# A change to a kernel

A Trainium2 kernel in raw Bass. Each change is traced through the code before it is run; then its result is given, and at the end why.

## The inputs

From the reference program:

~~~python
kernel_name = 'mk_xattn_ffn_d2_seqx_r4_b1fe95'
~~~

The reference program's inputs, by name, type and shape:

~~~text
x: float32 [4, 512, 256]
ctx_1024: float32 [4, 1024, 256]
mask_BxS2_bk0: bool [4, 1024]
L0_xattn_ln_x_g: float32 [256]
L0_xattn_ln_x_b: float32 [256]
L0_xattn_ln_l_g: float32 [256]
L0_xattn_ln_l_b: float32 [256]
L0_xattn_q_gamma: float32 [64]
L0_xattn_k_gamma: float32 [64]
L0_xattn_W_q: float32 [256, 256]
L0_xattn_W_kv: float32 [256, 512]
L0_xattn_W_out: float32 [256, 256]
L0_xattn_b_out: float32 [256]
L0_ffn_gate_w: float32 [16, 256]
L0_ffn_w_gate: float32 [16, 256, 128]
L0_ffn_w_up: float32 [16, 256, 128]
L0_ffn_w_down: float32 [16, 128, 256]
L0_ffn_ws_gate: float32 [256, 128]
L0_ffn_ws_up: float32 [256, 128]
L0_ffn_ws_down: float32 [128, 256]
L1_ffn_ln1_weight: float32 [256]
L1_ffn_ln1_bias: float32 [256]
L1_ffn_ln2_weight: float32 [256]
L1_ffn_ln2_bias: float32 [256]
L1_ffn_qkv_weight: float32 [384, 256]
L1_ffn_proj_weight: float32 [256, 256]
L1_ffn_router_weight: float32 [16, 256]
L1_ffn_moe_w1: float32 [16, 512, 256]
L1_ffn_moe_w2: float32 [16, 256, 512]
~~~

## The kernel

This version passes the check below. Parts that the changes do not touch are left out, as marked.

~~~python
from contextlib import ExitStack
import numpy as np
import concourse.bass as bass
from concourse import mybir
F32 = mybir.dt.float32
F32R = mybir.dt.float32r
F16 = mybir.dt.float16
I32 = mybir.dt.int32
U32 = mybir.dt.uint32
U8 = mybir.dt.uint8
ALU = mybir.AluOpType
ACT = mybir.ActivationFunctionType
AX = mybir.AxisListType
P = 128
B, S, D = 4, 512, 256
KC = D // P
TB = S // P
NT = B * TB
# ... lines 19 to 24 left out
E = 16
# ... lines 26 to 28 left out
NSLOT0 = (2 * NT * P + E * (P - 1)) // P
# ... lines 30 to 40 left out
ROWS = {"b_out": (0, D), "ln2_w": (D, D), "ln2_b": (2 * D, D), "gamma_q": (3 * D, DH0), "gamma_k": (3 * D + DH0, DH0)}
NROW = 3 * D + 2 * DH0
NSTEP = NT + 10
# ... lines 44 to 47 left out
def bc(ap, axis, n):
    a = ap.unsqueeze(axis)
    shape = list(a.shape)
    shape[axis] = n
    return a.broadcast_to(shape)
class BankRing:
    def __init__(self, banks, n, unit_done, evacuated):
        self.banks, self.n, self.unit_done, self.evac = banks, n, unit_done, evacuated
# ... lines 56 to 68 left out
    def wait_done(self, eng, key):
        eng.wait_ge(self.unit_done, self.done(key))
    def wait_evacuated(self, eng, key):
        eng.wait_ge(self.evacuated(key), self.unit[key] // self.n + 1)
def build(nc, a, out):
    ctx = ExitStack()
    with ctx:
        def sb(name, shape, dt=F32):
            return ctx.enter_context(nc.sbuf_tensor(name, shape, dt))
        def sem(name):
            return ctx.enter_context(nc.semaphore(name))
# ... lines 80 to 83 left out
        before = sb("before", [P, P], F16)
        ones16 = sb("ones16", [P, P], F16)
        iota = sb("iota", [P, P])
        token_id = sb("token_id", [P, NT])
# ... lines 88 to 91 left out
        mv = sb("mv", [P, 4, TB, 2])
        st = sb("st", [P, TB, 6])
        rstd = sb("rstd", [P, 4, TB])
        nwt = sb("nwt", [P, 2, 3, 48])
        lnt = sb("lnt", [P, 2, TB])
# ... lines 97 to 114 left out
        rrow = sb("rrow", [P, NT, 2])
        rtile = sb("rtile", [P, NT, 2])
        rowhot = sb("rowhot", [P, NT, 2, P], F16)
        tilehot = sb("tilehot", [P, NT, 2, 48], F16)
# ... lines 119 to 135 left out
        hT = place(at, "hT", [P, KC, NT * P])
# ... lines 137 to 142 left out
        hn = place(at, "hn", [P, 1, TB, D])
# ... lines 144 to 148 left out
        ctx_in = place(at, "ctx_in", [P, 2, TB, D])
        xn = place(at, "xn", [P, 2, TB, D])
# ... lines 151 to 185 left out
        un = place(at, "un", [P, B, D])
        uT = place(at, "uT", [P, KC, B * P])
# ... lines 188 to 191 left out
        dn = place(at, "dn", [P, B, D])
        dT = place(at, "dT", [P, KC, B * P])
        hid = place(at, "hid", [P, 2, B, D])
        l_n = place(at, "l_n", [P, B, D])
        lT = place(at, "lT", [P, KC, B * P])
# ... lines 197 to 221 left out
        y_rows = nc.dram_tensor("y_rows", (NSLOT0 * P, D), F32).ap()
        x_loaded = [sem(f"x_loaded{b}") for b in range(B)]
        ctx_loaded = [sem(f"ctx_loaded{i}") for i in range(2)]
        small_loaded = sem("small_loaded")
        wa_loaded = sem("wa_loaded")
        wb_loaded = sem("wb_loaded")
        consts_made = sem("consts_made")
        dve_step = sem("dve_step")
# ... lines 230 to 236 stand in the diff
        rkey_ready = sem("rkey_ready")
        rq_ready = sem("rq_ready")
        qdup_ready = sem("qdup_ready")
        qhi_ready = sem("qhi_ready")
        exp_consts_ready = sem("exp_consts_ready")
        pv_done = sem("pv_done")
        psums_added = sem("psums_added")
        attn_evacuated = sem("attn_evacuated")
        x_updated = sem("x_updated")
        hn_stored = sem("hn_stored")
        picks_ready = sem("picks_ready")
        rrow_ready = sem("rrow_ready")
        rowhot_ready = sem("rowhot_ready")
        out_stored = sem("out_stored")
# ... lines 251 to 257 stand in the diff
        gathered = [sem(f"gathered{i}") for i in range(NXG)]
        silu_ready = sem("silu_ready")
        y_stored = [sem(f"y_stored{i}") for i in range(3)]
        y_gathered = [sem(f"y_gathered{i}") for i in range(NYG)]
        combined = sem("combined")
        ctx_n_loaded = sem("ctx_n_loaded")
        ctx_t_loaded = sem("ctx_t_loaded")
# ... lines 265 to 271 left out
        l_stored = sem("l_stored")
# ... lines 273 to 283 left out
        ring = BankRing(ring_psum, NRING, unit_done, evacuated)
# ... lines 285 to 287 left out
        def row(name):
            o, n = ROWS[name]
            return rows[:, o:o + n]
# ... lines 291 to 297 left out
        for i in range(NSTEP):
# ... lines 299 to 304 left out
        ln_at = {k: i for i, k in enumerate(ln_order)}
# ... lines 306 to 309 left out
        def add_shared(pool, t):
            ring.wait_evacuated(pool, ("sy", t))
            pool.tensor_tensor(x[:, t, :], x[:, t, :], ysb[:, t % 2, :], ALU.add).then_inc(shared_added, 1)
        block = ctx.enter_context(nc.Block())
        @block.tensor
        def _(pe):
            def transposes(g):
                pe.wait_ge(ln_applied, ln_at[g] + 1)
                for k in range(KC):
                    bank = ring.take(pe, ("xT", g, k))
                    for t in range(TB):
                        last = pe.transpose(bank[:, t * P:(t + 1) * P], xn[:, g % 2, t, k * P:(k + 1) * P], ident[:, :])
                    last.then_inc(unit_done, 1)
            def projections(g):
                for k in range(KC):
                    ring.wait_evacuated(pe, ("xT", g, k))
# ... lines 326 to 395 left out
            def expert_norm_transposes(b):
                pe.wait_ge(ln_applied, ln_at["h", b] + 1)
                for k in range(KC):
                    bank = ring.take(pe, ("hT", b, k))
                    for t in range(TB):
                        last = pe.transpose(bank[:, t * P:(t + 1) * P], hn[:, 0, t, k * P:(k + 1) * P], ident[:, :])
                    last.then_inc(unit_done, 1)
            def router(b):
                for k in range(KC):
                    ring.wait_evacuated(pe, ("hT", b, k))
                bank = ring.take(pe, ("gate", b))
                for t in range(TB):
                    for k in range(KC):
                        last = pe.matmul(bank[:, t * E:(t + 1) * E], hT[:, k, (TB * b + t) * P:(TB * b + t + 1) * P],
# ... lines 410 to 459 left out
            def shared_up(t):
                bank = ring.take(pe, ("sgu", t))
                for k in range(KC):
                    last = pe.matmul(bank[:, 0:2 * M0], hT[:, k, t * P:(t + 1) * P], sh_gu[:, k, :],
# ... lines 464 to 480 left out
                if i >= 2:
                    shared_down(i - 2)
            def slot_sources(key, n):
                bank = ring.take(pe, key)
                for t in range(NT):
                    for k in range(2):
                        last = pe.matmul(bank[:, 0:n], rowhot[:, t, k, :], tilehot[:, t, k, 0:n],
# ... lines 488 to 494 stand in the diff
                pe.wait_ge(gathered[s % NXG], 16 * (s // NXG + 1))
                bank = ring.take(pe, ("xgT", s))
                for k in range(KC):
                    last = pe.transpose(bank[:, k * P:(k + 1) * P], xg[:, s % NXG, k * P:(k + 1) * P], ident[:, :])
                last.then_inc(unit_done, 1)
                expert[s] = pe.value_load(eslot_i[0:1, s:s + 1], min_val=0, max_val=E - 1)
# ... lines 501 to 518 left out
            for i in range(NSLOT0 + 3):
                if i < NSLOT0:
                    slot_turn(i)
                if 1 <= i <= NSLOT0:
                    slot_up(i - 1)
                if 2 <= i <= NSLOT0 + 1:
# ... lines 525 to 527 left out
            def turn_tokens(key, ln_key, src):
                pe.wait_ge(ln_applied, ln_at[ln_key] + 1)
                for k in range(KC):
                    bank = ring.take(pe, key + (k,))
                    for s in range(B):
                        last = pe.transpose(bank[:, s * P:(s + 1) * P], src[:, s, k * P:(k + 1) * P], ident[:, :])
                    last.then_inc(unit_done, 1)
            def context_scores(n):
                c, s = divmod(n, B)
                if s == 0:
                    for k in range(KC):
                        ring.wait_evacuated(pe, ("uT", c, k))
                for half in range(2):
                    bank = ring.take(pe, ("cs", n, half))
                    for k in range(KC):
                        last = pe.matmul(bank, uT[:, k, s * P:(s + 1) * P], ctx_t[:, k, s, half * 512:(half + 1) * 512],
# ... lines 544 to 562 left out
            def project_qkv(c):
                for k in range(KC):
                    ring.wait_evacuated(pe, ("dT", c, k))
                for s in range(B):
                    bank = ring.take(pe, ("qkv", c, s))
                    for k in range(KC):
                        last = pe.matmul(bank[:, 0:QKV], dT[:, k, s * P:(s + 1) * P], qkv_w[:, k, :],
# ... lines 570 to 578 left out
            def project_out(c):
                for k in range(KC):
                    ring.wait_evacuated(pe, ("oT", c, k))
                for i in range(2):
                    bank = ring.take(pe, ("po", c, i))
                    for t in range(2):
                        for k in range(KC):
                            last = pe.matmul(bank[:, t * D:(t + 1) * D], dT[:, k, (2 * i + t) * P:(2 * i + t + 1) * P],
                                             proj_w[:, k, :], start=(k == 0), stop=(k == KC - 1))
                    last.then_inc(unit_done, 1)
            def router2(c):
                for k in range(KC):
                    ring.wait_evacuated(pe, ("lT", c, k))
                bank = ring.take(pe, ("rt", c))
                for s in range(B):
                    for k in range(KC):
                        last = pe.matmul(bank[:, s * E:(s + 1) * E], lT[:, k, s * P:(s + 1) * P], router_w[:, k, :],
                                         start=(k == 0), stop=(k == KC - 1))
                last.then_inc(unit_done, 1)
            turn_tokens(("uT", 0), ("c", 0), un)
# ... lines 599 to 601 left out
            for i in range(NSTEP):
# ... lines 603 to 608 left out
                if i % B == 3 and i // B + 1 < TB:
                    turn_tokens(("uT", i // B + 1), ("c", i // B + 1), un)
                if i % B == 2 and 6 <= i < 6 + NT:
                    turn_tokens(("dT", (i - 6) // B), ("d", (i - 6) // B), dn)
# ... lines 613 to 618 left out
                if i % B == 3 and 11 <= i < 11 + NT:
                    turn_tokens(("lT", (i - 11) // B), ("l", (i - 11) // B), l_n)
# ... lines 621 to 665 left out
        def _(sp):
            for b in range(B):
                sp.dma_start(x[:, TB * b:TB * b + TB, :], a["x"][b].rearrange("(t p) d -> p t d", p=P)).then_inc(x_loaded[b], 16)
                if b == 0:
                    sp.dma_start(cols[:, :], a["cols"]).then_inc(small_loaded, 16)
                    sp.dma_start(rows[:, :], a["rows"]).then_inc(small_loaded, 16)
                    sp.dma_start(mask8[:, :], a["mask"]).then_inc(small_loaded, 16)
            def load_ctx(c):
                if c >= 2:
                    g = (c - 2) // 2 * 3 + (c - 2) % 2 + 1
                    sp.wait_ge(ln_applied, ln_at[g] + 1)
                sp.dma_start(ctx_in[:, c % 2, :, :],
# ... lines 678 to 686 left out
            for b in range(B):
# ... lines 688 to 690 left out
                sp.wait_ge(ln_applied, ln_at["h", b] + 1)
                sp.dma_start(h_rows[b * S:(b + 1) * S, :].rearrange("(t p) d -> p t d", p=P), hn[:, 0, :, :]).then_inc(hn_stored, 16)
# ... lines 693 to 699 left out
            for s in range(NSLOT0):
# ... lines 701 to 709 left out
            for c in range(TB):
# ... lines 711 to 713 left out
                sp.wait_ge(ln_applied, ln_at["l", c] + 1)
                sp.dma_start(l_rows.rearrange("(s c p) d -> p s c d", s=B, c=TB)[:, :, c, :], l_n[:, :, :]).then_inc(l_stored, 16)
# ... lines 716 to 727 left out
        def _(pool):
            count = [0]
            def link(ins):
                count[0] += 1
                ins.then_inc(pool_step, 1)
                pool.wait_ge(pool_step, count[0])
# ... lines 734 to 740 left out
            link(pool.memset(headsel[:, :], 1.0))
            link(pool.affine_select(out=headsel[:, 0:1], in_=headsel[:, 0:1], compare_op=ALU.is_gt, fill=0.0, base=DH0,
                                    pattern=[[0, 1]], channel_multiplier=-1))
            link(pool.affine_select(out=headsel[:, 1:2], in_=headsel[:, 1:2], compare_op=ALU.is_ge, fill=0.0, base=-DH0,
                                    pattern=[[0, 1]], channel_multiplier=1))
            link(pool.affine_select(out=before[:, :], in_=ones16[:, :], compare_op=ALU.is_gt, fill=0.0, base=0,
                                    pattern=[[1, P]], channel_multiplier=-1))
# ... lines 748 to 792 stand in the diff
                    ring.wait_done(pool, ("qT", b - 1, H0 - 1))
                for d in range(2):
                    last = pool.tensor_tensor(qdup[:, :, d, :], qn[:, :, :].rearrange("p t (h e) -> p (t h) e", h=H0),
                                              bc(rq[:, :], 2, DH0), ALU.mult)
                last.then_inc(qdup_ready, 1)
            def row_onehots(b):
                pool.wait_ge(rrow_ready, b + 1)
                for t in range(TB * b, TB * b + TB):
# ... lines 801 to 820 stand in the diff
                if t >= 2:
                    ring.wait_done(pool, ("smT", t - 2))
                pool.tensor_tensor(mid[:, t % 2, :], silu[:, t % 2, :], up[:, t % 2, :], ALU.mult).then_inc(shared_mid, 1)
                if t >= 2:
# ... lines 825 to 835 stand in the diff
                if s >= NXG:
                    ring.wait_done(pool, ("xgT", s - NXG))
                pool.indirect_dma_start(xg[:, s % NXG, :], None, h_rows,
                                        bass.IndirectOffsetOnAxis(ap=source[:, s:s + 1], axis=0)).then_inc(gathered[s % NXG], 16)
            for i in range(3):
                pool.wait_ge(y_stored[i], 16 * len(range(i, NSLOT0, 3)))
            def gather_results(n):
                if n >= NYG:
                    pool.wait_ge(combined, n - NYG + 1)
                for k in range(2):
                    pool.indirect_dma_start(yg[:, n % NYG, k, :], None, y_rows,
# ... lines 847 to 863 stand in the diff
                    pool.tensor_scalar(rowhot[:, t, k, :], iota[:, :], rrow[:, t, k:k + 1], None, ALU.is_equal)
                    last = pool.tensor_scalar(tilehot[:, t, k, :], iota[:, 0:NSLOT1], rtile[:, t, k:k + 1], token_id[:, t:t + 1],
                                              ALU.is_equal, ALU.mult)
            last.then_inc(hots2_ready, 1)
            pool.wait_ge(slots2_ready, 1)
            pool.wait_ge(l_stored, 16 * TB)
            for s in range(NSLOT1):
# ... lines 871 to 886 left out
        def _(act):
# ... lines 888 to 890 left out
            act.wait_ge(small_loaded, 48)
            act.wait_ge(exp_consts_ready, 1)
            def evac_turned(g):
                ring.wait_done(act, ("xT", g, 1))
# ... lines 895 to 897 left out
                act.activation(xnT[:, g % 2, 1, :], ring.bank(("xT", g, 1)), ACT.Identity, bias=col(n + "_b1"),
                               scale=col(n + "_g1")).then_inc(ring.evacuated(("xT", g, 1)), 1)
# ... lines 900 to 912 left out
            def copies(key, dst):
                ring.wait_done(act, key)
                act.activation(dst, ring.bank(key), ACT.Copy).then_inc(ring.evacuated(key), 1)
            def copies_part(key, dst, n):
                ring.wait_done(act, key)
                act.activation(dst, ring.bank(key)[:, 0:n], ACT.Copy).then_inc(ring.evacuated(key), 1)
# ... lines 919 to 948 left out
            def expert_norm_turned(b):
                for k in range(KC):
                    copies(("hT", b, k), hT[:, k, b * S:(b + 1) * S])
# ... lines 952 to 981 left out
            for i in range(NT + 2):
# ... lines 983 to 994 left out
                if i >= 2:
                    t = i - 2
                    if t >= 2:
                        act.wait_ge(shared_added, t - 1)
                    copies_part(("sy", t), ysb[:, t % 2, :], D)
            for i in range(NSLOT0 + 3):
                if 1 <= i <= NSLOT0:
                    s = i - 1
                    key = ("gu", s)
                    ring.wait_done(act, key)
                    if s >= 2:
                        ring.wait_evacuated(act, ("gu", s - 2))
                    act.activation(silu[:, s % 2, :], ring.bank(key)[:, 0:M0], ACT.Silu).then_inc(silu_ready, 1)
                if i >= 3:
# ... lines 1009 to 1014 stand in the diff
            for i in range(NSTEP):
                if i < NT:
                    if i >= 2:
                        ring.wait_done(act, ("cp", i - 2, 1))
                        if i >= 3:
                            act.wait_ge(x2_done, i - 2)
# ... lines 1021 to 1031 left out
                if phase == 3 and c + 1 < TB:
                    for k in range(KC):
                        ring.wait_done(act, ("cs", i, 1))
                        copies(("uT", c + 1, k), uT[:, k, :])
                if phase == 2 and 0 <= c - 1 < TB:
                    for k in range(KC):
                        key = ("dT", c - 1, k)
# ... lines 1039 to 1041 left out
                        act.activation(dT[:, k, :], ring.bank(key), ACT.Identity, bias=col(f"ln1_b{k}"),
# ... lines 1043 to 1052 left out
                if phase == 1 and 0 <= c - 2 < TB:
                    for k in range(KC):
                        copies(("oT", c - 2, k), dT[:, k, :])
                if phase == 3 and 0 <= c - 2 < TB:
                    for k in range(KC):
                        if c >= 3:
                            ring.wait_done(act, ("rt", c - 3))
                        copies(("lT", c - 2, k), lT[:, k, :])
# ... lines 1061 to 1080 left out
        def _(dve):
            count = [0]
            turn = [0]
            def link(ins):
                count[0] += 1
                ins.then_inc(dve_step, 1)
                dve.wait_ge(dve_step, count[0])
            def rsqrt(dst, var, n, scale, floor, add):
                v, t, y = (nwt[:, turn[0], i, 0:n] for i in range(3))
                turn[0] ^= 1
                link(dve.tensor_scalar(v, var, scale, floor, ALU.mult, ALU.add if add else ALU.max))
                link(dve.tensor_scalar(y.bitcast(I32), v.bitcast(I32), -0.5, RSQRT_SEED, ALU.mult, ALU.add))
                for i in range(3):
                    link(dve.tensor_tensor(t, y, y, ALU.mult))
                    link(dve.scalar_tensor_tensor(t, t, -0.5, v, ALU.mult, ALU.mult))
                    last = dve.scalar_tensor_tensor(dst if i == 2 else y, t, 1.5, y, ALU.add, ALU.mult)
# ... lines 1097 to 1106 stand in the diff
                    src = x[:, key[1]:NT:TB, :]
                elif isinstance(key, tuple):
                    src = x[:, TB * key[1]:TB * key[1] + TB, :]
                elif key % 3 == 0:
                    b = key // 3
                    dve.wait_ge(x_loaded[b], 16)
                    src = x[:, TB * b:TB * b + TB, :]
                else:
                    b, gg = divmod(key, 3)
                    dve.wait_ge(ctx_loaded[gg - 1], 16 * (b + 1))
                    src = ctx_in[:, gg - 1, :, :]
                for t in range(TB):
                    last = dve.bn_stats(st[:, t, :], src[:, t, :])
                link(last)
                for t in range(TB):
                    last = dve.bn_aggr(mv[:, i % 4, t, :], st[:, t, :])
                link(last)
                var, r = mv[:, i % 4, :, 1], rstd[:, i % 4, :]
                if isinstance(key, tuple) and key[0] == "d" or not isinstance(key, tuple) and key % 3 == 0:
                    link(rsqrt(r, var, TB, 1.0, 1e-5, True))
                    t = lnt[:, 0, :]
                    if isinstance(key, tuple):
                        dve.tensor_copy(hid_rstd[:, :], r)
# ... lines 1130 to 1138 stand in the diff
                n = "ln_l" if g % 3 == 0 else "ln_x"
                if g >= 2:
                    ring.wait_done(dve, ("v", g - 2, 1))
                dve.tensor_scalar(xnT[:, g % 2, 0, :], ring.bank(key), col(n + "_g0"), col(n + "_b0"),
                                  ALU.mult, ALU.add).then_inc(ring.evacuated(key), 1)
            def key_low(g):
                gg = g % 3
                span = slice(gg * S, (gg + 1) * S)
                for p in range(NPAIR):
                    bank = ring.bank(("kT", g, p))
                    dve.wait_ge(khi_ready, g * NPAIR + p + 1)
                    dve.tensor_tensor(kstack[DH0:P, 2 * p, span], bank[0:DH0, :],
                                      kstack[0:DH0, 2 * p, span].bitcast(F32), ALU.subtract)
                    dve.tensor_tensor(kstack[0:DH0, 2 * p + 1, span], bank[DH0:P, :],
                                      kstack[DH0:P, 2 * p + 1, span].bitcast(F32),
                                      ALU.subtract).then_inc(ring.evacuated(("kT", g, p)), 1)
            def key_norms(g):
# ... lines 1156 to 1160 left out
                ins = dve.tensor_copy(t, ring.bank(key)[:, 0:n])
                ins.then_inc(ring.evacuated(key), 1)
                ring.wait_evacuated(dve, key)
                dst = rkey[:, b % 2, gg * TB:(gg + 1) * TB, :].rearrange("p t h -> p (t h)")
                rsqrt(dst, t, n, 1.0 / DH0, 1e-16, False).then_inc(rkey_ready, 1)
            def query_norms(b):
# ... lines 1167 to 1170 left out
                rsqrt(rq[:, :], ssq[:, :], TB * H0, 1.0 / DH0, 1e-16, False).then_inc(rq_ready, 1)
            def query_low(b):
                for h in range(H0):
                    key = ("qT", b, h)
                    dve.wait_ge(qhi_ready, b * H0 + h + 1)
                    dve.scalar_tensor_tensor(qlo[:, h, :], ring.bank(key), gqk[:, 0:1], qhi[:, h, :].bitcast(F32),
                                             ALU.mult, ALU.subtract).then_inc(ring.evacuated(key), 1)
            def add_probs(b, p, j):
# ... lines 1179 to 1186 left out
                src = probs[:, n % 3, :, :].rearrange("p h q -> p (h q)")
                dst = psums[:, m % 2, :]
                if j == 0:
                    dve.tensor_copy(dst, src).then_inc(psums_added, 1)
                else:
                    dve.tensor_tensor(dst, dst, src, ALU.add).then_inc(psums_added, 1)
# ... lines 1193 to 1202 left out
            def add_attention(b):
                dve.wait_ge(bias_added, b + 1)
                for i in range(2):
                    key = ("wo", b, i)
                    ring.wait_done(dve, key)
                    xs = x[:, TB * b + 2 * i:TB * b + 2 * i + 2, :].rearrange("p t d -> p (t d)")
                    dve.tensor_tensor(xs, ring.bank(key), xs, ALU.add).then_inc(ring.evacuated(key), 1)
                for i in range(2):
                    ring.wait_evacuated(dve, ("wo", b, i))
            def choose(b):
# ... lines 1213 to 1228 left out
                link(dve.scalar_tensor_tensor(weight[:, ts, :], top8[:, :, 0:2], 2.5, bc(wtmp[:, :, 1], 2, 2), ALU.mult, ALU.mult))
                pick_experts(b)
            def pick_experts(b):
                ts = slice(TB * b, TB * b + TB)
                for k in range(2):
                    last = dve.tensor_tensor(pick[:, k, ts, :], bc(iota[:, 0:E], 1, TB), bc(idxf[:, :, k], 2, E), ALU.is_equal)
# ... lines 1235 to 1241 left out
            def place_choices(b):
# ... lines 1243 to 1246 left out
                for k in range(2):
                    tmp = ptmp[:, k * TB:(k + 1) * TB, :]
                    ins = dve.tensor_tensor(tmp, pick[:, k, ts, :], counted, ALU.mult)
                    if k == 1 and b < B - 1:
                        ins.then_inc(ring.evacuated(key), 1)
                        ring.wait_evacuated(dve, key)
                    else:
                        link(ins)
                    link(dve.tensor_reduce(rank[:, ts, k], tmp, AX.X, ALU.add))
                if b == B - 1:
                    dve.tensor_copy(etiles[:, 0, :], ring.bank(key)[:, TB * E:(TB + 1) * E]).then_inc(ring.evacuated(key), 1)
                link(dve.tensor_copy(rank_i[:, ts, :], rank[:, ts, :]))
                link(dve.tensor_scalar(part_i[:, ts, :], rank_i[:, ts, :], P - 1, None, ALU.bitwise_and))
                link(dve.tensor_copy(rrow[:, ts, :], part_i[:, ts, :]))
                link(dve.tensor_scalar(part_i[:, ts, :], rank_i[:, ts, :], P.bit_length() - 1, None, ALU.arith_shift_right))
# ... lines 1262 to 1268 stand in the diff
            link(dve.tensor_reduce(gbound[:, DH0:DH0 + 1], gbound[:, 0:DH0], AX.X, ALU.max, apply_absolute_value=True))
            link(dve.tensor_scalar(gbound[:, DH0 + 1:DH0 + 2], gbound[:, DH0:DH0 + 1], -(DH0 ** 0.5), 80.0, ALU.mult, ALU.add))
            link(dve.tensor_scalar(lbias[:, :], gbound[:, DH0 + 1:DH0 + 2], 0.0, None, ALU.min))
# ... lines 1272 to 1285 stand in the diff
                query_low(b)
# ... lines 1287 to 1294 stand in the diff
                    for j in range(KT0):
                        add_probs(b, p, j)
                        if j == 4 and p == 1:
                            normalize_attention(b, 0)
                        if j == 1 and p == 0 and b:
                            choose(b - 1)
                        if j == 7 and p == 1 and b:
# ... lines 1302 to 1308 stand in the diff
            link(dve.tensor_reduce(etiles[:, 1, :], ecmp[:, 0:E, :], AX.X, ALU.add))
            link(dve.tensor_tensor_scan(etiles[:, 2, :], etiles[:, 1, :], zero16[:, :], 0.0, ALU.add, ALU.add))
            link(dve.tensor_tensor(etiles[:, 0, :], etiles[:, 2, :], etiles[:, 1, :], ALU.subtract))
            for k in range(2):
                link(dve.tensor_tensor(ptmp[:, :, :], pick[:, k, :, :], bc(etiles[:, 0, :], 1, NT), ALU.mult))
# ... lines 1314 to 1323 stand in the diff
            dve.tensor_scalar(eslot_i[:, 0:NSLOT0], eslot[:, 0:NSLOT0], float(E - 1), None, ALU.min).then_inc(eslot_ready, 1)
            dve.tensor_tensor(slot_u[:, :, :], dest_f[:, :, :], rrow[:, :, :], ALU.add)
            ring.wait_done(dve, ("source", 0))
            dve.tensor_copy(source[:, 0:NSLOT0], ring.bank(("source", 0))[:, 0:NSLOT0]).then_inc(ring.evacuated(("source", 0)), 1)
            ring.wait_evacuated(dve, ("source", 0))
            link_to = dve.tensor_copy(eslot[:, 0:1], eslot_i[:, 0:1])
            link_to.then_inc(slots_ready, 1)
            def copy_out(key, dst, n):
                ring.wait_done(dve, key)
                dve.tensor_copy(dst, ring.bank(key)[:, 0:n]).then_inc(ring.evacuated(key), 1)
            for i in range(NSLOT0 + 3):
                if i < NSLOT0:
# ... lines 1336 to 1338 left out
                if 1 <= i <= NSLOT0:
# ... lines 1340 to 1346 left out
                if 2 <= i <= NSLOT0 + 1:
# ... lines 1348 to 1351 left out
            def combine(n):
                t = tile_of(n)
                dve.wait_ge(y_gathered[n % NYG], 32 * (n // NYG + 1))
                if n == 0:
                    dve.wait_ge(shared_added, NT)
                link(dve.scalar_tensor_tensor(x[:, t, :], yg[:, n % NYG, 0, :], weight[:, t, 0:1], x[:, t, :], ALU.mult, ALU.add))
                dve.scalar_tensor_tensor(x[:, t, :], yg[:, n % NYG, 1, :], weight[:, t, 1:2], x[:, t, :], ALU.mult,
                                         ALU.add).then_inc(combined, 1)
# ... lines 1360 to 1366 stand in the diff
                    for half in range(2):
                        ring.wait_evacuated(dve, ("cs", n - 2, half))
                for half in range(2):
                    ring.wait_done(dve, ("cs", n, half))
                    last = dve.tensor_reduce(cmax[:, n % 2, half:half + 1], ring.bank(("cs", n, half)), AX.X, ALU.max)
                link(last)
                link(dve.tensor_tensor(cmax[:, n % 2, 2:3], cmax[:, n % 2, 0:1], cmax[:, n % 2, 1:2], ALU.max))
# ... lines 1374 to 1383 left out
            def attend_scores(c):
# ... lines 1385 to 1388 left out
                for k in range(B):
                    n = B - k
                    q = qkv[:, k:B, 0:H1 * DH1].rearrange("p s (g r d) -> p s g r d", g=KV1, d=DH1)
                    key = bc(bc(qkv[:, k, H1 * DH1:(H1 + KV1) * DH1].rearrange("p (g d) -> p g d", d=DH1), 2, H1 // KV1), 1, n)
# ... lines 1393 to 1401 left out
                dve.tensor_tensor(att_d[:, :, :, :], att_s[:, :, :, :], bc(att_m[:, 0, :, :], 3, B), ALU.subtract).then_inc(att_diff, 1)
            def attend_values(c):
# ... lines 1404 to 1406 left out
                link(dve.tensor_tensor(att_e[:, :, :, :], att_e[:, :, :, :], bc(att_m[:, 1, :, :], 3, B), ALU.mult))
                if c:
                    ring.wait_done(dve, ("oT", c - 1, KC - 1))
                for k in range(B):
                    n = B - k
                    v = bc(qkv[:, k, (H1 + KV1) * DH1:QKV].rearrange("p (g d) -> p g d", d=DH1), 2, H1 // KV1)
                    dst = att_o if k == 0 else prod
                    for s in range(n):
                        last = dve.tensor_tensor(dst[:, s, :].rearrange("p (g r d) -> p g r d", g=KV1, d=DH1), v,
                                                 bc(att_e[:, k + s, :, k].rearrange("p (g r) -> p g r", g=KV1), 3, DH1), ALU.mult)
                    link(last)
                    if k:
                        last = dve.tensor_tensor(att_o[:, k:B, :], att_o[:, k:B, :], prod[:, 0:n, :], ALU.add)
                        if k < B - 1:
                            link(last)
                last.then_inc(att_done, 1)
            def start_hidden(c):
# ... lines 1424 to 1430 stand in the diff
                link(last)
            def add_hidden(c):
                dve.wait_ge(ln_applied, ln_at["d", c] + 1)
                dve.tensor_tensor(x[:, c:NT:TB, :], x[:, c:NT:TB, :], hid[:, c % 2, :, :], ALU.add).then_inc(x3_done, 1)
            def add_projection(c):
                for i in range(2):
                    key = ("po", c, i)
                    ring.wait_done(dve, key)
                    xs = hid[:, c % 2, 2 * i:2 * i + 2, :]
                    dve.tensor_tensor(xs, ring.bank(key).rearrange("p (t d) -> p t d", t=2), xs, ALU.add).then_inc(ring.evacuated(key), 1)
                for i in range(2):
                    ring.wait_evacuated(dve, ("po", c, i))
            def router_diff(c):
# ... lines 1444 to 1447 left out
                dve.tensor_tensor(rl[:, 0, :, :], logits, bc(rm[:, 0, :], 2, E), ALU.subtract).then_inc(ring.evacuated(key), 1)
                ring.wait_evacuated(dve, key)
                dve.tensor_copy(rm[:, 1, :], rm[:, 0, :]).then_inc(rl_diff, 1)
            def choose2(c):
# ... lines 1452 to 1455 left out
                link(dve.tensor_tensor(score[:, :, :], rl[:, 1, :, :], bc(rm[:, 1, :], 2, E), ALU.mult))
# ... lines 1457 to 1464 left out
                for k in range(2):
                    last = dve.tensor_tensor(pick[:, k, ts, :], bc(iota[:, 0:E], 1, B), bc(idxf[:, :, k], 2, E), ALU.is_equal)
                link(last)
                link(dve.tensor_tensor(chosen[:, ts, :], pick[:, 0, ts, :], pick[:, 1, ts, :], ALU.add))
            for i in range(NSTEP):
# ... lines 1470 to 1474 left out
                if 1 <= i <= NT:
                    if i >= 3:
                        ring.wait_done(dve, ("co", i - 3))
                    copy_out(("cp", i - 1, 1), cprobT[:, (i - 1) % 2, 512:1024], 512)
                if 2 <= i <= NT + 1:
                    add_context(i - 2)
                if phase == 2 and c + 1 < TB:
# ... lines 1482 to 1497 stand in the diff
                if phase == 0 and 0 <= c - 3 < TB:
                    choose2(c - 3)
            for t in range(NT):
                last = dve.tensor_tensor(earlier[:, t + 1, :], earlier[:, t, :], chosen[:, t, :], ALU.add)
                if t < NT - 1:
                    link(last)
            last.then_inc(picks2_ready, 1)
# ... lines 1505 to 1511 left out
            for k in range(2):
                link(dve.tensor_tensor(ptmp[:, :, :], pick[:, k, :, :], bc(iota[:, 0:E], 1, NT), ALU.mult))
# ... lines 1514 to 1517 left out
            link(dve.tensor_copy(rrow[:, :, :], part_i[:, :, :]))
            link(dve.tensor_scalar(part_i[:, :, :], rank_i[:, :, :], P.bit_length() - 1, None, ALU.arith_shift_right))
            link(dve.tensor_copy(rtile[:, :, :], part_i[:, :, :]))
            link(dve.scalar_tensor_tensor(rtile[:, :, :], dest_f[:, :, :], float(RT1), rtile[:, :, :], ALU.mult, ALU.add))
            link(dve.scalar_tensor_tensor(rtile[:, :, :], keep[:, :, :], -1000.0, rtile[:, :, :], ALU.mult, ALU.add))
            dve.tensor_scalar(rtile[:, :, :], rtile[:, :, :], 1000.0, None, ALU.add).then_inc(places2_ready, 1)
            dve.wait_ge(places2_ready, 1)
            for t in range(DVE_HOTS):
                for k in range(2):
                    dve.tensor_scalar(rowhot[:, t, k, :], iota[:, :], rrow[:, t, k:k + 1], None, ALU.is_equal)
                    last = dve.tensor_scalar(tilehot[:, t, k, :], iota[:, 0:NSLOT1], rtile[:, t, k:k + 1], token_id[:, t:t + 1],
                                             ALU.is_equal, ALU.mult)
# ... lines 1530 to 1593 left out
def kernel(**inputs):
# ... lines 1595 to 1598 left out
    a = {n: nc.dram_tensor(f"in_{n}", v.shape, mybir.dt.from_np(v.dtype), kind="ExternalInput").ap() for n, v in arrays.items()}
    out = nc.dram_tensor("out", (B, S, D), F32, kind="ExternalOutput").ap()
# ... lines 1601 to 1603 left out
~~~

## The check

Each version is built for the chip and then run in the instruction-level simulator with its race detector on. The run must end, and the outputs must be finite and agree with the reference within bounds. A version can fail by a data race, a semaphore race, a deadlock, NaN or inf, wrong values, a read of memory that it has not written, or a refusal by the build. The simulator fills memory that was never written with NaN and refuses most reads of bytes that still belong to an earlier tile. The race detector takes semaphore waits and drains, with what follows from them, as order. Queue order serves between TensorE's matmuls and transposes, except in the row-tile case below; on another engine it does not order a compute instruction's write after an earlier compute instruction's read, whatever the distance. It also counts as data races, when nothing orders them, two engines on one PSUM bank and 32-partition quadrant, reads included; two matmuls from different row tiles of one tiling mode into one bank and quadrant; and two Pool instructions in which different Q7 cores both read or both write the same 16 partitions, the cores being counted from each operand's start partition. A wait on an engine's compute instruction covers its earlier compute instructions. Most reads of SBUF or PSUM bytes last written under another tensor's name are refused, padding included.

## Change 1, to the kernel above

~~~diff
--- before.py
+++ after.py
@@ -230,7 +230,6 @@
         pool_step = sem("pool_step")
         unit_done = sem("unit_done")
         evacuated = [sem(f"evacuated{i}") for i in range(NRING)]
-        stats_ready = sem("stats_ready")
         ln_applied = sem("ln_applied")
         bias_added = sem("bias_added")
         khi_ready = sem("khi_ready")
@@ -251,7 +250,6 @@
         e_loaded = sem("e_loaded")
         shared_mid = sem("shared_mid")
         shared_added = sem("shared_added")
-        tiles_placed = sem("tiles_placed")
         tilehot_ready = sem("tilehot_ready")
         eslot_ready = sem("eslot_ready")
         slots_ready = sem("slots_ready")
@@ -488,7 +486,7 @@
                                          start=(t == 0 and k == 0), stop=(t == NT - 1 and k == 1))
                 last.then_inc(unit_done, 1)
             pe.wait_ge(rowhot_ready, B)
-            pe.wait_ge(tilehot_ready, 2)
+            pe.wait_ge(tilehot_ready, 1)
             slot_sources(("source", 0), NSLOT0)
             expert = {}
             def slot_turn(s):
@@ -748,45 +746,11 @@
             pool.iota(iota[:, :], pattern=[[1, P]], base=0, channel_multiplier=0, allow_small_or_imprecise_dtypes=True)
             pool.iota(token_id[:, :], pattern=[[P, NT]], base=0, channel_multiplier=1, allow_small_or_imprecise_dtypes=True)
             pool.iota(thresholds[:, :], pattern=[[P, E]], base=0, channel_multiplier=0, allow_small_or_imprecise_dtypes=True).then_inc(consts_made, 1)
-            def apply_norm(key):
-                i = ln_at[key]
-                pool.wait_ge(stats_ready, i + 1)
-                if isinstance(key, tuple) and key[0] != "h":
-                    kind, c = key
-                    src = hid[:, c % 2, :, :] if kind == "l" else x[:, c:NT:TB, :]
-                    dst = {"c": un, "d": dn, "l": l_n}[kind]
-                    if key == ("c", 0):
-                        ring.wait_done(pool, ("y", NSLOT0 - 1))
-                    if c:
-                        ring.wait_done(pool, ({"c": "uT", "d": "dT", "l": "lT"}[kind], c - 1, KC - 1))
-                        if kind == "l":
-                            pool.wait_ge(l_stored, 16 * c)
-                elif isinstance(key, tuple):
-                    b = key[1]
-                    src, dst = x[:, TB * b:TB * b + TB, :], hn[:, 0, :, :]
-                    if b >= 1:
-                        pool.wait_ge(hn_stored, 16 * b)
-                        ring.wait_done(pool, ("hT", b - 1, 1))
-                else:
-                    g = key
-                    if g >= 2:
-                        ring.wait_done(pool, ("xT", g - 2, 1))
-                    dst = xn[:, g % 2, :, :]
-                    src = x[:, TB * (g // 3):TB * (g // 3) + TB, :] if g % 3 == 0 else ctx_in[:, (g % 3 - 1), :, :]
-                for t in range(TB):
-                    last = pool.tensor_scalar(dst[:, t, :], src[:, t, :], mv[:, i % 4, t, 0:1], rstd[:, i % 4, t:t + 1],
-                                              ALU.subtract, ALU.mult)
-                if isinstance(key, tuple) and key[0] == "l":
-                    link(last)
-                    link(pool.tensor_tensor(dst[:, :, :], dst[:, :, :], bc(row("ln2_w"), 1, B), ALU.mult))
-                    last = pool.tensor_tensor(dst[:, :, :], dst[:, :, :], bc(row("ln2_b"), 1, B), ALU.add)
-                last.then_inc(ln_applied, 1)
-                if not isinstance(key, tuple) and key % 3 == 0:
-                    b = key // 3
-                    pool.wait_ge(ln_applied, i + 1)
-                    pool.wait_ge(small_loaded, 48)
-                    xs = x[:, TB * b:TB * b + TB, :]
-                    pool.tensor_tensor(xs, xs, bc(row("b_out"), 1, TB), ALU.add).then_inc(bias_added, 1)
+            def add_bias(b):
+                pool.wait_ge(ln_applied, ln_at[3 * b] + 1)
+                pool.wait_ge(small_loaded, 48)
+                xs = x[:, TB * b:TB * b + TB, :]
+                pool.tensor_tensor(xs, xs, bc(row("b_out"), 1, TB), ALU.add).then_inc(bias_added, 1)
             def queries_twice(b):
                 pool.wait_ge(rq_ready, b + 1)
                 if b:
@@ -801,20 +765,14 @@
                     for k in range(2):
                         last = pool.tensor_scalar(rowhot[:, t, k, :], iota[:, :], rrow[:, t, k:k + 1], None, ALU.is_equal)
                 last.then_inc(rowhot_ready, 1)
-            apply_norm(0)
-            apply_norm(1)
+            add_bias(0)
             for b in range(B):
                 queries_twice(b)
-                apply_norm(3 * b + 2)
                 if b + 1 < B:
-                    apply_norm(3 * b + 3)
-                    apply_norm(3 * b + 4)
+                    add_bias(b + 1)
                 if b:
                     row_onehots(b - 1)
-                apply_norm(("h", b))
             for t in range(NT):
-                if t == 10:
-                    row_onehots(B - 1)
                 ring.wait_evacuated(pool, ("sgu", t))
                 if t == 0:
                     ring.wait_done(pool, ("wo", B - 1, 1))
@@ -825,11 +783,6 @@
                     add_shared(pool, t - 2)
             for t in (NT - 2, NT - 1):
                 add_shared(pool, t)
-            pool.wait_ge(tiles_placed, 1)
-            for t in range(NT):
-                last = pool.tensor_scalar(tilehot[:, t, 1, 0:NSLOT0], iota[:, 0:NSLOT0], rtile[:, t, 1:2], token_id[:, t:t + 1],
-                                          ALU.is_equal, ALU.mult)
-            last.then_inc(tilehot_ready, 1)
             pool.wait_ge(slots_ready, 1)
             pool.wait_ge(hn_stored, 16 * B)
             for s in range(NSLOT0):
@@ -847,17 +800,8 @@
                                             bass.IndirectOffsetOnAxis(ap=slot_u[:, tile_of(n), k:k + 1], axis=0)).then_inc(y_gathered[n % NYG], 16)
             for n in range(B):
                 gather_results(n)
-            apply_norm(("c", 0))
-            for i in range(NSTEP):
-                if i % B == 1 and i // B + 1 < TB:
-                    for n in range(B * (i // B + 1), B * (i // B + 2)):
-                        gather_results(n)
-                if i % B == 2 and i // B + 1 < TB:
-                    apply_norm(("c", i // B + 1))
-                if i % B == 1 and 5 <= i < 5 + NT:
-                    apply_norm(("d", (i - 5) // B))
-                if i % B == 2 and 10 <= i:
-                    apply_norm(("l", (i - 10) // B))
+            for n in range(B, NT):
+                gather_results(n)
             pool.wait_ge(places2_ready, 1)
             for t in range(DVE_HOTS, NT):
                 for k in range(2):
@@ -1009,6 +953,8 @@
                     s = i - 3
                     if s >= 3:
                         act.wait_ge(y_stored[s % 3], 16 * (s // 3))
+                    if s == 0:
+                        act.wait_ge(shared_added, NT)
                     copies_part(("y", s), ysb[:, s % 3, :], D)
             for k in range(KC):
                 copies(("uT", 0, k), uT[:, k, :])
@@ -1097,10 +1043,8 @@
                     if i < 2:
                         link(last)
                 return last
-            def norm_stats(key):
+            def normalize(key):
                 i = ln_at[key]
-                if i >= 4:
-                    dve.wait_ge(ln_applied, i - 3)
                 if isinstance(key, tuple) and key[0] == "l":
                     src = hid[:, key[1] % 2, :, :]
                 elif isinstance(key, tuple) and key[0] != "h":
@@ -1130,9 +1074,41 @@
                     link(dve.tensor_tensor(t, r, r, ALU.mult))
                     link(dve.tensor_tensor(t, t, var, ALU.mult))
                     link(rsqrt(lnt[:, 1, :], t, TB, 1.0, 1e-5, True))
-                    dve.tensor_tensor(r, r, lnt[:, 1, :], ALU.mult).then_inc(stats_ready, 1)
+                    link(dve.tensor_tensor(r, r, lnt[:, 1, :], ALU.mult))
                 else:
-                    rsqrt(r, var, TB, 1.0, 1e-5, True).then_inc(stats_ready, 1)
+                    link(rsqrt(r, var, TB, 1.0, 1e-5, True))
+                kind = key[0] if isinstance(key, tuple) else "a"
+                if kind == "a":
+                    if key >= 2:
+                        ring.wait_done(dve, ("xT", key - 2, 1))
+                    dst = xn[:, key % 2, :, :]
+                elif kind == "h":
+                    dst = hn[:, 0, :, :]
+                    if key[1]:
+                        dve.wait_ge(hn_stored, 16 * key[1])
+                        ring.wait_done(dve, ("hT", key[1] - 1, 1))
+                else:
+                    c = key[1]
+                    dst = {"c": un, "d": dn, "l": l_n}[kind]
+                    if key == ("c", 0):
+                        ring.wait_done(dve, ("y", NSLOT0 - 1))
+                    if c:
+                        ring.wait_done(dve, ({"c": "uT", "d": "dT", "l": "lT"}[kind], c - 1, KC - 1))
+                        if kind == "l":
+                            dve.wait_ge(l_stored, 16 * c)
+                for t in range(TB):
+                    if kind == "l":
+                        dve.scalar_tensor_tensor(dst[:, t, :], src[:, t, :], mv[:, i % 4, t, 0:1], row("ln2_w"), ALU.subtract, ALU.mult)
+                    else:
+                        last = dve.tensor_scalar(dst[:, t, :], src[:, t, :], mv[:, i % 4, t, 0:1], rstd[:, i % 4, t:t + 1],
+                                                 ALU.subtract, ALU.mult)
+                if kind == "l":
+                    turned = dve.tensor_copy(lnt[:, 0, :], lnt[:, 1, :])
+                    link(turned)
+                    for t in range(TB):
+                        last = dve.scalar_tensor_tensor(dst[:, t, :], dst[:, t, :], rstd[:, i % 4, t:t + 1], row("ln2_b"),
+                                                        ALU.mult, ALU.add)
+                last.then_inc(ln_applied, 1)
             def evac_turned(g):
                 key = ("xT", g, 0)
                 ring.wait_done(dve, key)
@@ -1262,7 +1238,7 @@
                 dve.tensor_copy(rtile[:, ts, :], part_i[:, ts, :]).then_inc(rrow_ready, 1)
             dve.wait_ge(small_loaded, 48)
             dve.wait_ge(consts_made, 1)
-            norm_stats(0)
+            normalize(0)
             link(dve.tensor_tensor(gqk[:, :], col("gamma_q"), col("gamma_k"), ALU.mult))
             link(dve.tensor_scalar(gqk[:, :], gqk[:, :], DH0 ** -0.5, None, ALU.mult))
             link(dve.tensor_tensor(gbound[:, 0:DH0], row("gamma_q"), row("gamma_k"), ALU.mult))
@@ -1272,14 +1248,14 @@
             flat = mbias[:, :, :].rearrange("p b t -> p (b t)")
             link(dve.tensor_scalar(flat, mask8[:, :].bitcast(U8), BIG, -BIG, ALU.mult, ALU.add))
             dve.tensor_scalar(flat, flat, lbias[:, 0:1], None, ALU.add).then_inc(exp_consts_ready, 1)
-            norm_stats(1)
+            normalize(1)
             evac_turned(0)
             for b in range(B):
                 g = 3 * b
                 evac_turned(g + 1)
                 key_low(g)
                 query_norms(b)
-                norm_stats(g + 2)
+                normalize(g + 2)
                 evac_turned(g + 2)
                 key_norms(g)
                 key_low(g + 1)
@@ -1287,8 +1263,8 @@
                 key_norms(g + 1)
                 key_low(g + 2)
                 if b + 1 < B:
-                    norm_stats(g + 3)
-                    norm_stats(g + 4)
+                    normalize(g + 3)
+                    normalize(g + 4)
                     evac_turned(g + 3)
                 key_norms(g + 2)
                 for p in range(NPAIR):
@@ -1302,7 +1278,7 @@
                             place_choices(b - 1)
                 normalize_attention(b, 1)
                 add_attention(b)
-                norm_stats(("h", b))
+                normalize(("h", b))
             choose(B - 1)
             place_choices(B - 1)
             link(dve.tensor_tensor(ecmp[:, 0:E, :], bc(etiles[:, 0, :], 2, E), bc(thresholds[:, :], 1, E), ALU.is_gt))
@@ -1314,10 +1290,16 @@
                 link(dve.tensor_reduce(dest_f[:, :, k], ptmp[:, :, :], AX.X, ALU.add))
             link(dve.tensor_tensor(rtile[:, :, :], rtile[:, :, :], dest_f[:, :, :], ALU.add))
             ins = dve.tensor_scalar(dest_f[:, :, :], rtile[:, :, :], float(P), None, ALU.mult)
-            ins.then_inc(tiles_placed, 1)
+            link(ins)
+            row_b = B - 1
+            for t in range(TB * row_b, NT):
+                for k in range(2):
+                    last = dve.tensor_scalar(rowhot[:, t, k, :], iota[:, :], rrow[:, t, k:k + 1], None, ALU.is_equal)
+            last.then_inc(rowhot_ready, 1)
             for t in range(NT):
-                last = dve.tensor_scalar(tilehot[:, t, 0, 0:NSLOT0], iota[:, 0:NSLOT0], rtile[:, t, 0:1], token_id[:, t:t + 1],
-                                         ALU.is_equal, ALU.mult)
+                for k in range(2):
+                    last = dve.tensor_scalar(tilehot[:, t, k, 0:NSLOT0], iota[:, 0:NSLOT0], rtile[:, t, k:k + 1],
+                                             token_id[:, t:t + 1], ALU.is_equal, ALU.mult)
             last.then_inc(tilehot_ready, 1)
             link(dve.tensor_tensor(ecmp[:, 0:NSLOT0, :], bc(etiles[:, 2, :], 1, NSLOT0), bc(iota[:, 0:NSLOT0], 2, E), ALU.is_le))
             link(dve.tensor_reduce(eslot[:, 0:NSLOT0], ecmp[:, 0:NSLOT0, :], AX.X, ALU.add))
@@ -1360,7 +1342,7 @@
             for n in range(B):
                 combine(n)
             dve.wait_ge(combined, B)
-            norm_stats(("c", 0))
+            normalize(("c", 0))
             link(dve.memset(att_s[:, :, :, :], -BIG))
             def context_max(n):
                 if n >= 2:
@@ -1424,7 +1406,6 @@
                 i = ln_at["d", c]
                 if c >= 2:
                     dve.wait_ge(ln_applied, ln_at["l", c - 2] + 1)
-                dve.wait_ge(stats_ready, i + 1)
                 for s in range(B):
                     last = dve.tensor_scalar(hid[:, c % 2, s, :], x[:, c + s * TB, :], mv[:, i % 4, s, 0:1], hid_rstd[:, s:s + 1],
                                              ALU.subtract, ALU.mult)
@@ -1482,16 +1463,16 @@
                     for n in range(B * (c + 1), B * (c + 2)):
                         combine(n)
                     dve.wait_ge(combined, B * (c + 2))
-                    norm_stats(("c", c + 1))
+                    normalize(("c", c + 1))
                 if phase == 1 and 0 <= c - 1 < TB:
-                    norm_stats(("d", c - 1))
+                    normalize(("d", c - 1))
                     start_hidden(c - 1)
                 if phase == 3 and 0 <= c - 1 < TB:
                     attend_scores(c - 1)
                 if phase == 0 and 0 <= c - 2 < TB:
                     attend_values(c - 2)
                 if phase == 2 and 0 <= c - 2 < TB:
-                    norm_stats(("l", c - 2))
+                    normalize(("l", c - 2))
                 if phase == 3 and 0 <= c - 2 < TB:
                     router_diff(c - 2)
                     add_hidden(c - 2)
~~~

### Trace

1. Hunks in diff order.
   - `stats_ready` and `tiles_placed` are removed.
   - PE waits `tilehot_ready` for 1, not 2.
   - Pool loses `apply_norm` and keeps `add_bias(b)` on `x` and `bias_added`.
   - Pool no longer makes the one-hots of block 3 or the k=1 `tilehot`.
   - The Pool gathers n=4..15 become one plain loop.
   - ACT gains `shared_added >= NT` before its first `("y", 0)` copy.
   - DVE `norm_stats` becomes `normalize`, which writes `xn`, `hn`, `un`, `dn`, `l_n` and increments `ln_applied`.
   - DVE makes `rowhot` t=12..15 and all of `tilehot`.
   - `start_hidden` loses its `stats_ready` wait.

2. Do the new applications read finished statistics? `bn_aggr` is followed by `link(last)`. Both branches now end in a link: `link(dve.tensor_tensor(r, r, lnt[:, 1, :], ALU.mult))` or `link(rsqrt(...))`. The Trainium skill's Vector page says the DRAIN does not make a same-engine read-after-write safe, so these links are required, and they are there. `start_hidden` reads `mv` and `hid_rstd`; the copy to `hid_rstd` precedes the linked `t = r*r`. Nothing in it needed the dropped wait.

3. Is `mv[:, i % 4]` or `rstd` overwritten under an old read? Key index 4 reuses slot 0, and `dve.wait_ge(ln_applied, i - 3)` is gone. The readers are now DVE instructions ahead of `link(last)` after `bn_stats`, and that wait covers earlier DVE instructions before `bn_aggr` writes. The same wait guards `rstd`. At the last index, 27, the form is identical.

4. The "l" branch. Four `scalar_tensor_tensor` instructions write `(src-mean)*w`. `turned` copies `lnt[:,1]` to `lnt[:,0]`, and its link covers those four. The second four then read `dst` in place with `rstd` and `ln2_b`. `lnt[:,1]` was written by `normalize(0)`. `rows` is covered by `small_loaded >= 48` at the DVE start. All operands are SBUF float32 from partition 0, with `[P, 1]` scalars. Algebraically the result equals the old scaling by rstd, then w, then plus b.

5. Destination reuse. `xn` slot g%2 waits `("xT", g-2, 1)`: g=2 waits on xT 0, and g=3 on xT 1. `hn` for b=1 waits `hn_stored >= 16` and `("hT", 0, 1)`. `l_n` for c=1 waits `l_stored >= 16` and `("lT", 0, 1)`. `un` at c=0 waits `("y", NSLOT0-1)`. Pool also held all `y_stored` and `hn_stored` waits before writing `un`. Does DVE inherit them? It has run `combine(0..3)`, which waits `y_gathered`. Those DMAs were issued after Pool's waits, so the order is transitive.

6. Can DVE now block the engines it waits for? For b=0, `normalize(2)` needs xT 0, which `evac_turned(0)` already required. `normalize(3)` and `normalize(4)` need xT 1 and 2, both drained by earlier `evac_turned` calls. `("h", 1)` needs hT 0, and `choose(0)` inside block 1 already used the router result of block 0. Later, c1 at i=2 needs uT 0; c2 at i=6 needs uT 1, turned by PE at i=3; d1 at i=9 needs dT 0 from i=6; l1 at i=14 needs lT 0 from i=11. Each lies several steps back.

7. Does `ln_at` match the increments? Old Pool order was 0,1,2,3,4,h0,5,..., then c0,c1,d0,c2,d1,c3,l0,d2,l1,d3,l2,l3. The DVE calls give the same sequence; at i=10 the c3 call precedes l0. The lines of `ln_order` are left out, but the removed Pool code followed this order too.

8. `x` across engines. `add_bias(b)` waits for `ln_at[3 * b] + 1`, so DVE has read `x`. `add_attention` waits `bias_added`. Pool's `add_shared` used to follow the "h" read in Pool's program; now that read is on DVE. The `sy` result depends on `hT`, hence on `ln_applied` for h, so the write follows the read. `combine(0)` keeps `shared_added >= NT`.

9. The one-hots. Pool raises `rowhot_ready` three times (b=0,1,2) and DVE once, for t=12..15. PE waits for B=4, the full total, so no subset meets it. `rrow` is linked in `place_choices`, and `rtile` is followed by `link(ins)`. All 16 tiles with k=0,1 of `tilehot` precede its single increment; NSLOT0 = (4096+2032)//128 = 47, inside 48. `iota` and `token_id` are covered by `consts_made`.

10. What else did Pool's old `tilehot_ready` order? It came after every `add_shared`, so PE's source matmul, and all expert work, followed those reads. Could ACT now overwrite `ysb` under `add_shared(14)` or `add_shared(15)`? The new `act.wait_ge(shared_added, NT)` at s=0 stands before the first write, and slots 1 and 2 follow on ACT. The last reads of `silu` and `up` are in the shared mid products; `shared_mid` leads to PE, then `sy`, which ACT drains before the expert loop. Expert `mid` writes lie behind the same PE chain. ACT's new wait cannot cycle: Pool's last adds need only `sy` copies already issued.

11. Second use of the one-hots. DVE rewrites `rrow` and `rowhot` after `("source", 0)` was done, which required Pool's three increments. Pool's second writes follow `places2_ready`.

12. The early gathers. For n >= NYG they wait `combined >= n-NYG+1`, so each `yg` slot has been consumed. All `y_stored` waits precede gather 0. Pool waits only on DVE here, and DVE needs nothing later from Pool before those gathers. NYG's value is left out; the formula holds for any value, though placement of `yg` cannot be summed.

13. Weighing. The riskiest new access is ACT's `ysb` write against Pool's last shared additions, closed by the added `shared_added` wait. Next is the `un` write on DVE, closed through `y_gathered` and `("y", NSLOT0-1)`. No printed line leaves a fault; remaining risk sits in unseen placements. The forecast is that the version passes.

Verdict before the run: it passes the check (chance of passing: 86 in 100).

### Result

The version passed the check.

## Why change 1 passed

A near version failed with a data race:

~~~text
RaceCondition: Single-core race (core 0)
WRITE(ysb_120) without proper synchronization with prior op READ(ysb_120) which is Pool instruction #85, but this WRITE is only synchronized with Pool instructions through #84.
Prior Instruction I-5824 :  PL TensorTensor wait:S[evacuated0]>=64 out=[dt.float32@x_res_set+3584:[[4096, 128], [1, 256]]] in=[dt.float32@x_res_set+3584:[[4096, 128], [1, 256]], dt.float32@ysb_120_set:[[768, 128], [1, 256]]] op=AluOpType.add  update:S[shared_added]++1
[cut]
~~~

From that version to this one:

~~~diff
--- before.py
+++ after.py
@@ -954,4 +954,6 @@
                     if s >= 3:
                         act.wait_ge(y_stored[s % 3], 16 * (s // 3))
+                    if s == 0:
+                        act.wait_ge(shared_added, NT)
                     copies_part(("y", s), ysb[:, s % 3, :], D)
             for k in range(KC):
~~~

The easiest place to break is `ysb`, which holds the shared results and then the expert results. In the kernel before the change, Pool's k=1 `tilehot` block came after every `add_shared`. PE waited `tilehot_ready` for 2 before the source matmul, so expert work, and ACT's `copies_part(("y", s), ysb[:, s % 3, :], D)`, followed Pool's last reads.

The change moves that block to DVE and waits for 1. It removes the Pool increment that covered those reads. Pool still issues the `xg` gathers after its adds, but the message below shows that this does not order the last adds before the write. ACT's remaining wait in the shared loop, `act.wait_ge(shared_added, t - 1)`, reaches 14 at t=15, which is only `add_shared(13)`.

The near version shows the result. Its message names a read of `ysb_120` by Pool instruction #85 at `x_res_set+3584`; 3584/256 = 14, so it is `add_shared(14)`, reading `ysb` slot 0. The write is ordered only through #84, likely `add_shared(13)`. The writer is not named in full; likely it is ACT's copy for `("y", 0)`, also slot 0.

`if s == 0: act.wait_ge(shared_added, NT)` puts all 16 adds before that first write, and later slots follow on ACT. The deciding rule comes from the stated check and the message: a write needs a wait that covers the other engine's earlier read.

On a chip. No chip run of this version is shown, and a pass in the simulator leaves that open.

The trace in hindsight. The forecast was right. Step 10 decided it: it found the ordering lost with Pool's `tilehot` block and closed it with the `shared_added` wait.

Step 6 is false in "needs xT 0, which `evac_turned(0)` already required", and likewise for xT 2. `normalize(2)` waits `("xT", 0, 1)`, while DVE's `evac_turned` waits the k=0 key. What comes earlier on DVE is `key_low`, whose `khi_ready` wait depends on projections that need both k.

Steps 6, 7, 8 and 10 rested partly on left-out lines: `choose`, `ln_order`, the PE waits of the shared up and down products. Step 12 left `NYG` and the placement of `yg` open. The pass settles these doubts for the simulator: no cycle, no mismatch of `ln_at`, no overlap reported.

To carry over. When work moves off an engine and its increment goes with it, list the earlier reads on that engine which the increment also covered, and find a wait that still orders each before the next write to a reused buffer such as `ysb`.
